# A change to a kernel

A Trainium2 kernel in Tile for eight cores. Each change is traced through the code before it is run; then its result is given, and at the end why.

## The inputs

From the reference program:

~~~python
kernel_name = 'mk_prb_d1_jaxref_r4_0970cb'
_drawn_inputs = setup_float32
def setup_float32(seed: int=0):
    np.random.seed(seed)
    _w = jnp.asarray
    def _L0_attn_setup():
        import jax, jax.numpy as jnp
        import numpy as np
        B, L, D = (2, 512, 256)
        H, HD = (16, 64)
        LD = 64
        key = jax.random.key(0)
        ks = jax.random.split(key, 6)
        s = lambda fan_in: 1.0 / np.sqrt(fan_in)
        x_bld = jax.random.normal(ks[0], (B, L, D), dtype=jnp.float32)
        Wq = jax.random.normal(ks[1], (D, H, HD), dtype=jnp.float32) * s(D)
        Wkv_down = jax.random.normal(ks[2], (D, LD), dtype=jnp.float32) * s(D)
        Wk_up = jax.random.normal(ks[3], (LD, H, HD), dtype=jnp.float32) * s(LD)
        Wv_up = jax.random.normal(ks[4], (LD, H, HD), dtype=jnp.float32) * s(LD)
        Wout = jax.random.normal(ks[5], (H, HD, D), dtype=jnp.float32) * s(H * HD)
        return {'x_bld': x_bld, 'Wq': Wq, 'Wkv_down': Wkv_down, 'Wk_up': Wk_up, 'Wv_up': Wv_up, 'Wout': Wout}
    _L0_attn_in = _L0_attn_setup()
    def _L0_ffn_setup():
        import jax, jax.numpy as jnp
        import numpy as np
        D_MODEL = 256
        key = jax.random.key(0)
        k_x, k_w, k_a1, k_a2 = jax.random.split(key, 4)
        x = jax.random.normal(k_x, (4, 512, D_MODEL), dtype=jnp.float32)
        weight = jax.random.normal(k_w, (D_MODEL, D_MODEL), dtype=jnp.float32) * 0.02
        aux_weight1 = jax.random.normal(k_a1, (D_MODEL, D_MODEL), dtype=jnp.float32) * 0.02
        aux_weight2 = jax.random.normal(k_a2, (D_MODEL, D_MODEL), dtype=jnp.float32) * 0.02
        bias = jnp.zeros((D_MODEL,), dtype=jnp.float32)
        return {'x': x, 'weight': weight, 'aux_weight1': aux_weight1, 'aux_weight2': aux_weight2, 'bias': bias}
    _L0_ffn_in = _L0_ffn_setup()
    _d = {'L0_attn_x_bld': _L0_attn_in['x_bld'], 'L0_attn_Wq': _L0_attn_in['Wq'], 'L0_attn_Wkv_down': _L0_attn_in['Wkv_down'], 'L0_attn_Wk_up': _L0_attn_in['Wk_up'], 'L0_attn_Wv_up': _L0_attn_in['Wv_up'], 'L0_attn_Wout': _L0_attn_in['Wout'], 'L0_ffn_weight': _L0_ffn_in['weight'], 'L0_ffn_aux_weight1': _L0_ffn_in['aux_weight1'], 'L0_ffn_aux_weight2': _L0_ffn_in['aux_weight2'], 'L0_ffn_bias': _L0_ffn_in['bias']}
    _x0 = _d['L0_attn_x_bld']
    _d['L0_attn_x_bld'] = jax.random.normal(jax.random.fold_in(jax.random.key(0), 1), (8, 1024, 256), dtype=_x0.dtype)
    del _x0
    return _d
def setup_float32(seed=0):
    import zlib
    import numpy as np
    out = dict(_drawn_inputs(seed))
    spreads = {'L0_ffn_bias': (0.0, 0.1)}
    factors = {}
    for name, (base, spread) in spreads.items():
        noise = np.random.default_rng([zlib.crc32(name.encode()), seed]).standard_normal(out[name].shape)
        drawn = base * np.exp(spread * noise) if base else spread * noise
        out[name] = jnp.asarray(drawn.astype(out[name].dtype))
    for name, factor in factors.items():
        out[name] = (out[name] * factor).astype(out[name].dtype)
    return out
def setup_inputs():
    return {k: jnp.asarray(v).astype(jnp.bfloat16) for k, v in setup_float32(0).items()}
~~~

## The kernel

This version passes the check below.

~~~python
import concourse.tile as tile
from concourse import bass, mybir
from concourse.libnrt import PhysicalAddress
from concourse.replica_groups import get_dma_mask_from_physical, logical_to_physical_core_id
BF = mybir.dt.bfloat16
F32 = mybir.dt.float32
ACT = mybir.ActivationFunctionType
ALU = mybir.AluOpType
ET = mybir.EngineType
NC = 4
ORDER = (0, 3, 2, 1)
LAST = ORDER[-1]
def input_shard_spec():
    return {"L0_attn_x_bld": (("core_a", "core_b", "hbm"), None, None)}
def kernel(tc, ins, outs):
    nc = tc.nc
    x = ins["L0_attn_x_bld"]
    out = outs[0]
    with (
        tc.sbuf_pool(name="const", bufs=1) as cp,
        tc.sbuf_pool(name="work", bufs=2) as wp,
        tc.sbuf_pool(name="pp", bufs=8) as pp,
        tc.psum_pool(name="ps", bufs=2) as sps,
        tc.psum_pool(name="po", bufs=2) as ops,
        tc.psum_pool(name="pm", bufs=2) as mps,
    ):
        recv = cp.tile([128, 8, 8, 256], BF, name="recv")
        with tc.collective(replica_groups=[list(range(8))], shared_outs=[recv[:]], sems=NC + 1) as cc:
            with tc.manual_schedule(engines={ET.PE, ET.Activation, ET.DVE, ET.Pool}):
                body(tc, nc, cc, ins, x, out, recv, cp, wp, pp, sps, ops, mps)
def body(tc, nc, cc, ins, x, out, recv, cp, wp, pp, sps, ops, mps):
    warm = cp.tile([128, 512], BF, name="warm")
    nc.vector.memset(warm[:], 0.0)
    x_sb = cp.tile([128, 8, 256], BF, name="x_sb")
    xr = x[0].rearrange("(t p) d -> p t d", p=128)
    kv_sb = cp.tile([128, 1024], BF, name="kv_sb")
    wq_sb = cp.tile([128, 2, 1024], BF, name="wq_sb")
    wqr = ins["L0_attn_Wq"].rearrange("(c p) h k -> p c (h k)", p=128)
    wd_sb = cp.tile([128, 2, 2, 64], BF, name="wd_sb")
    wdr = ins["L0_attn_Wkv_down"].rearrange("(c p) l -> p c l", p=128)
    wo_sb = cp.tile([128, 8, 256], BF, name="wo_sb")
    w1_sb = cp.tile([128, 2, 256], BF, name="w1_sb")
    w2_sb = cp.tile([128, 2, 256], BF, name="w2_sb")
    w3_sb = cp.tile([128, 2, 256], BF, name="w3_sb")
    bias_sb = cp.tile([128, 256], BF, name="bias_sb")
    ident = cp.tile([128, 128], BF, name="ident")
    nc.sync.dma_start(out=x_sb[:, 0:2, :], in_=xr[:, 0:2, :])
    nc.scalar.dma_start(out=kv_sb[0:64, :], in_=ins["L0_attn_Wk_up"].rearrange("c h k -> c (h k)"))
    nc.sync.dma_start(out=wq_sb[:, :, 0:512], in_=wqr[:, :, 0:512])
    nc.scalar.dma_start(out=kv_sb[64:128, :], in_=ins["L0_attn_Wv_up"].rearrange("c h k -> c (h k)"))
    nc.sync.dma_start(out=x_sb[:, 2:4, :], in_=xr[:, 2:4, :])
    nc.scalar.dma_start(out=wd_sb[:, :, 0, :], in_=wdr)
    nc.sync.dma_start(out=wq_sb[:, :, 512:1024], in_=wqr[:, :, 512:1024])
    nc.sync.dma_start(out=x_sb[:, 4:6, :], in_=xr[:, 4:6, :])
    nc.sync.dma_start(out=x_sb[:, 6:8, :], in_=xr[:, 6:8, :])
    nc.sync.dma_start(out=wo_sb[:], in_=ins["L0_attn_Wout"].rearrange("(j s) k o -> (s k) j o", s=2))
    nc.sync.dma_start(out=w1_sb[:], in_=ins["L0_ffn_weight"].rearrange("(c p) o -> p c o", p=128))
    nc.sync.dma_start(out=w2_sb[:], in_=ins["L0_ffn_aux_weight1"].rearrange("(c p) o -> p c o", p=128))
    nc.sync.dma_start(out=w3_sb[:], in_=ins["L0_ffn_aux_weight2"].rearrange("(c p) o -> p c o", p=128))
    nc.sync.dma_start(out=bias_sb[:], in_=ins["L0_ffn_bias"][None, :].to_broadcast([128, 256]))
    nhalf = cp.tile([128, 2], F32, name="nhalf")
    nc.gpsimd.memset(nhalf[:], -0.5)
    nc.gpsimd.memset(ident[:], 1.0)
    nc.gpsimd.affine_select(out=ident[:], in_=ident[:], pattern=[[-1, 128]], compare_op=ALU.is_equal,
                            fill=0.0, base=0, channel_multiplier=1)
    wkbd = cp.tile([128, 8, 128], BF, name="wkbd")
    wvbd = cp.tile([128, 8, 128], BF, name="wvbd")
    nc.vector.memset(wkbd[:], 0.0)
    nc.vector.memset(wvbd[:], 0.0)
    lat_aug = cp.tile([128, 8, 65], BF, name="lat_aug")
    nc.vector.memset(lat_aug[:, :, 64:65], 1.0)
    flip = [0]
    def stage(shape, dt):
        flip[0] += 1
        if flip[0] % 2:
            return mps.tile(shape, dt, name="m")
        return ops.tile(shape, dt, name="o")
    def misc(shape, dt):
        return mps.tile(shape, dt, name="m")
    st = cp.tile([128, 8, 6], F32, name="st")
    mv = cp.tile([128, 8, 2], F32, name="mv")
    rstd = cp.tile([128, 8, 1], F32, name="rstd")
    xn = cp.tile([128, 8, 256], BF, name="xn")
    xnT = cp.tile([128, 2, 1024], BF, name="xnT")
    def ln_stats(i):
        for t in (2 * i, 2 * i + 1):
            nc.vector.bn_stats(out=st[:, t, :], in_=x_sb[:, t, :])
            nc.vector.bn_aggr(out=mv[:, t, :], in_=st[:, t, :])
        t2 = slice(2 * i, 2 * i + 2)
        nc.gpsimd.tensor_scalar_add(rstd[:, t2, :], mv[:, t2, 1:2], 1e-5)
        nc.gpsimd.tensor_tensor(out=rstd[:, t2, :], in0=rstd[:, t2, :], in1=nhalf[:, :, None], op=ALU.pow)
    def ln_norm(i, eng):
        for t in (2 * i, 2 * i + 1):
            eng.tensor_scalar(out=xn[:, t, :], in0=x_sb[:, t, :], scalar1=mv[:, t, 0:1],
                              scalar2=rstd[:, t, :], op0=ALU.subtract, op1=ALU.mult)
    def evac(eng, out_, in_):
        if eng == "A":
            nc.scalar.copy(out=out_, in_=in_)
        else:
            nc.vector.tensor_copy(out=out_, in_=in_)
    def xn_t(i, alloc, eng):
        pt = alloc([128, 2, 2, 128], BF)
        for c in range(2):
            for k in range(2):
                nc.tensor.transpose(pt[:, c, k, :], xn[:, 2 * i + k, c * 128:(c + 1) * 128], ident[:])
        evac(eng, xnT[:, :, i * 256:(i + 1) * 256], pt[:].rearrange("p c k q -> p c (k q)"))
    wqT = cp.tile([128, 8, 2, 128], BF, name="wqT")
    wqk = cp.tile([128, 2, 8, 128], BF, name="wqk")
    wvo = cp.tile([128, 8, 256], BF, name="wvo")
    w12T = cp.tile([128, 2, 256], BF, name="w12T")
    w1T = cp.tile([128, 2, 256], BF, name="w1T")
    wf = cp.tile([128, 2, 256], BF, name="wf")
    xf = cp.tile([128, 8, 256], F32, name="xf")
    def kv_t(dst, col, js, alloc, engs):
        pt = alloc([128, 4, 128], BF)
        for i, j in enumerate(js):
            nc.tensor.transpose(pt[:, i, :], kv_sb[:, j * 128:(j + 1) * 128], ident[:])
        for s in range(2):
            h = slice(s * 64, s * 64 + 64)
            evac(engs[s], dst[h, js[0]:js[-1] + 1, h], pt[h, :, col:col + 64])
    def wq_t(jj, alloc, eng):
        pt = alloc([128, 2, 2, 128], BF)
        for k in range(2):
            for c in range(2):
                nc.tensor.transpose(pt[:, k, c, :], wq_sb[:, c, (2 * jj + k) * 128:(2 * jj + k + 1) * 128], ident[:])
        evac(eng, wqT[:, 2 * jj:2 * jj + 2].rearrange("p a b c -> p (a b c)"), pt[:].rearrange("p a b c -> p (a b c)"))
    def wqk_mm(half, c, alloc, eng):
        pw = alloc([128, 4, 128], F32)
        for i in range(4):
            j = 4 * half + i
            nc.tensor.matmul(pw[:, i, :], lhsT=wqT[:, j, c, :], rhs=wkbd[:, j, :], start=True, stop=True)
        evac(eng, wqk[:, c, 4 * half:4 * half + 4, :], pw[:])
    latT = cp.tile([128, 1024], BF, name="latT")
    def lat(i, alloc, engs):
        pl = alloc([128, 384], F32)
        q = slice(i * 256, i * 256 + 256)
        for c in range(2):
            nc.tensor.matmul(pl[:, 0:256], lhsT=wd_sb[:, c, :, :].rearrange("p a l -> p (a l)"),
                             rhs=xnT[:, c, q], start=(c == 0), stop=(c == 1))
        for k in range(2):
            t = 2 * i + k
            for c in range(2):
                nc.tensor.matmul(pl[:, 256 + 64 * k:320 + 64 * k], lhsT=xnT[:, c, t * 128:(t + 1) * 128],
                                 rhs=wd_sb[:, c, 0, :], start=(c == 0), stop=(c == 1))
        evac(engs[0], latT[:, q], pl[:, 0:256])
        evac(engs[1], lat_aug[:, 2 * i:2 * i + 2, 0:64], pl[:, 256:384].rearrange("p (a b) -> p a b", a=2))
    def wvo_mm(i, eng="D"):
        pw = misc([128, 2, 256], F32)
        for k in range(2):
            nc.tensor.matmul(pw[:, k, :], lhsT=wvbd[:, 2 * i + k, :], rhs=wo_sb[:, 2 * i + k, :], start=True, stop=True)
        evac(eng, wvo[:, 2 * i:2 * i + 2], pw[:])
    def w1_t():
        pt = misc([128, 2, 2, 128], BF)
        for c in range(2):
            for k in range(2):
                nc.tensor.transpose(pt[:, k, c, :], w1_sb[:, c, k * 128:(k + 1) * 128], ident[:])
        nc.vector.tensor_copy(out=w1T[:].rearrange("p a b -> p (a b)"), in_=pt[:].rearrange("p a b c -> p (a b c)"))
    def wf_mm(dst, lh, rh):
        pw = misc([128, 2, 256], F32)
        for m in range(2):
            for c in range(2):
                nc.tensor.matmul(pw[:, m, :], lhsT=lh[:, c, m * 128:(m + 1) * 128], rhs=rh[:, c, :],
                                 start=(c == 0), stop=(c == 1))
        nc.vector.tensor_copy(out=dst[:], in_=pw[:])
    hbs = {}
    def ffn_a(i):
        pf = misc([128, 2, 256], F32)
        for k in range(2):
            for c in range(2):
                t = 2 * i + k
                nc.tensor.matmul(pf[:, k, :], lhsT=xnT[:, c, t * 128:(t + 1) * 128], rhs=wf[:, c, :],
                                 start=(c == 0), stop=(c == 1))
        hbs[i] = wp.tile([128, 2, 256], F32, name="hb")
        nc.vector.tensor_add(hbs[i][:], pf[:], bias_sb[:, None, :].to_broadcast([128, 2, 256]))
    def ffn_b(i):
        nc.scalar.activation(out=hbs[i][:], in_=hbs[i][:], func=ACT.Tanh)
        nc.gpsimd.tensor_add(xf[:, 2 * i:2 * i + 2, :], hbs[i][:], x_sb[:, 2 * i:2 * i + 2, :])
    qT = cp.tile([128, NC, 8, 256], BF, name="qT")
    def qproj(c, j, eng="D", alloc=misc):
        pq = alloc([128, 256], F32)
        for k in range(2):
            nc.tensor.matmul(pq[:], lhsT=wqk[:, k, j, :], rhs=xnT[:, k, c * 256:(c + 1) * 256],
                             start=(k == 0), stop=(k == 1))
        evac(eng, qT[:, c, j, :], pq[:])
    rall = cp.tile([128, NC, 8, 2, 2], F32, name="rall")
    outt = cp.tile([128, NC, 2, 256], BF, name="outt")
    ons = {c: cp.tile([128, 2, 8, 128], BF, name=f"on{c}") for c in range(NC)}
    oTs = {c: cp.tile([128, 8, 256], BF, name=f"oT{c}") for c in range(NC)}
    def y_half(c, qb):
        py = misc([128, 256], F32)
        for j in range(8):
            nc.tensor.matmul(py[:], lhsT=oTs[c][:, j, qb * 128:(qb + 1) * 128], rhs=wvo[:, j, :],
                             start=(j == 0), stop=(j == 7))
        nc.vector.tensor_add(outt[:, c, qb], py[:], xf[:, 2 * c + qb, :])
    def send(ci, c, tt):
        lo, hi = tt[0] - 2 * c, tt[-1] - 2 * c + 1
        for arm in tc.SwitchCoreId([ET.Pool, ET.SP], n=128):
            me = arm.logical % 8
            base = arm.logical - me
            dst = logical_to_physical_core_id(base, arm.node_id_4)
            dpa = PhysicalAddress.from_phys(dst, node_id=arm.node_id_4)
            if me == 0:
                orr = out.rearrange("b (t p) d -> p b t d", p=128)
                nc.sync.dma_start(out=orr[:, 0, tt[0]:tt[-1] + 1, :], in_=outt[:, c, lo:hi])
            else:
                mask = get_dma_mask_from_physical(arm.pa.phys, dst)
                cc.remote_dma(recv[:, me, tt[0]:tt[-1] + 1, :], outt[:, c, lo:hi], remote_sem=cc.sems[ci],
                              pid=dpa.pnc, routing_id=dpa.rid, dma_engine_mask=mask)
    def receive(ci, tt, engs):
        for arm in tc.SwitchCoreId([ET.Pool, ET.SP, ET.Activation], n=128):
            me = arm.logical % 8
            base = arm.logical - me
            dst = logical_to_physical_core_id(base, arm.node_id_4)
            if me == 0:
                cc.wait_entry_barrier(synchronizes=[recv[:]])
                inc = 0
                for r in range(1, 8):
                    p = logical_to_physical_core_id(base + r, arm.node_id_4)
                    inc += bin(get_dma_mask_from_physical(p, dst)).count("1")
                cc.wait_inc(cc.sems[ci], inc, acquire=[recv[:]])
                orr = out.rearrange("b (t p) d -> p b t d", p=128)
                for i, t in enumerate(tt):
                    engs[i].dma_start(out=orr[:, 1:8, t, :], in_=recv[:, 1:8, t, :])
    def s_part(c, j, g):
        sp = sps.tile([128, 2, 512], F32, name="s")
        pt = pp.tile([128, 2, 512], BF, name="pt")
        if g < c:
            blocks = [(2 * g, 0, 0), (2 * g + 1, 256, 0)]
            w = 512
        else:
            blocks = [(2 * c, 0, 0), (2 * c + 1, 256, 128)]
            w = 384
        for kb, col, q0 in blocks:
            for s in range(2):
                h = slice(s * 64, s * 64 + 64)
                nc.tensor.matmul(sp[:, s, col:col + 256 - q0], lhsT=latT[h, kb * 128:(kb + 1) * 128],
                                 rhs=qT[h, c, j, q0:256], start=True, stop=True)
        nc.scalar.activation(out=pt[:, :, 0:w], in_=sp[:, :, 0:w], func=ACT.Exp, scale=0.125)
        if g == c:
            v = pt[:].rearrange("p s (b q) -> p s b q", b=2)[:, :, :, 0:128]
            nc.gpsimd.affine_select(out=v, in_=v, pattern=[[0, 2], [0, 2], [1, 128]], compare_op=ALU.is_ge,
                                    fill=0.0, base=0, channel_multiplier=-1)
        return pt, blocks
    pos = {}
    seen = {}
    def pv_part(c, j, pt, blocks):
        first = (c, j) not in pos
        if first:
            pos[c, j] = ops.tile([128, 2, 2, 65], F32, name="o")
            seen[c, j] = 0
        po = pos[c, j]
        for kb, col, q0 in blocks:
            for qb in range(q0 // 128, 2):
                for s in range(2):
                    o = col + qb * 128 - q0
                    nc.tensor.matmul(po[:, qb, s, :], lhsT=pt[:, s, o:o + 128], rhs=lat_aug[:, kb, :],
                                     start=first, stop=True, skip_group_check=True)
                    first = False
        seen[c, j] += 1
        if seen[c, j] == c + 1:
            nc.vector.reciprocal(out=rall[:, c, j], in_=po[:, :, :, 64])
            nc.vector.tensor_mul(ons[c][:, :, j, :].rearrange("p b (s k) -> p b s k", s=2), po[:, :, :, 0:64],
                                 rall[:, c, j][:, :, :, None].to_broadcast([128, 2, 2, 64]))
            return True
        return False
    def tr(c, j):
        pt = misc([128, 2, 128], BF)
        for qb in range(2):
            nc.tensor.transpose(pt[:, qb, :], ons[c][:, qb, j, :], ident[:])
        nc.vector.tensor_copy(out=oTs[c][:, j, :], in_=pt[:].rearrange("p a b -> p (a b)"))
    ws = sps.tile([128, 2, 512], F32, name="s")
    for _ in range(6):
        nc.tensor.matmul(ws[:, 0, :], lhsT=warm[:, 0:128], rhs=warm[:], start=True, stop=True)
    ln_stats(0)
    ln_norm(0, nc.vector)
    kv_t(wkbd, 0, [0, 1, 2, 3], stage, "AA")
    kv_t(wkbd, 0, [4, 5, 6, 7], stage, "AA")
    xn_t(0, stage, "D")
    nc.gpsimd.tensor_copy(out=wd_sb[:, :, 1, :], in_=wd_sb[:, :, 0, :])
    wq_t(0, stage, "A")
    wq_t(1, stage, "D")
    lat(0, stage, "DD")
    wqk_mm(0, 0, stage, "A")
    wqk_mm(0, 1, stage, "D")
    wq_t(2, stage, "A")
    wq_t(3, stage, "A")
    for j in range(4):
        qproj(0, j, "AD"[j % 2], stage)
    for i in (1, 2, 3):
        ln_stats(i)
        ln_norm(i, nc.gpsimd)
    G = []
    for c in ORDER:
        for j in range(8):
            G += [(c, j, g) for g in [c] + list(range(c))]
    B = [G[i:i + 2] for i in range(0, len(G), 2)]
    nb = len(B)
    first_b = {}
    last_b = {}
    for b, gs in enumerate(B):
        for (c, j, g) in gs:
            first_b.setdefault((c, j), b)
            last_b[c, j] = b
    fill = {}
    def at(b, *fs):
        fill.setdefault(b, []).extend(fs)
    def L(f, *a):
        return lambda: f(*a)
    at(0, L(wqk_mm, 1, 0, misc, "A"), L(wqk_mm, 1, 1, misc, "D"), L(xn_t, 1, misc, "D"))
    at(1, *[L(qproj, 0, j, "AD"[j % 2]) for j in range(4, 8)])
    at(1, L(xn_t, 2, misc, "D"))
    at(2, L(xn_t, 3, misc, "D"), L(lat, 1, misc, "DD"), L(lat, 2, misc, "DD"), L(lat, 3, misc, "DD"))
    at(3, *[L(qproj, 3, j, "AD"[j % 2]) for j in range(0, 4)])
    at(4, L(qproj, 3, 4), L(qproj, 3, 5))
    at(5, L(qproj, 3, 6), L(qproj, 3, 7))
    b = 6
    at(b, L(kv_t, wvbd, 64, [0, 1, 2, 3], misc, "DD"))
    at(b + 1, L(kv_t, wvbd, 64, [4, 5, 6, 7], misc, "DD"))
    at(b + 2, L(wvo_mm, 0), L(w1_t))
    at(b + 3, L(wvo_mm, 1), L(wf_mm, w12T, w2_sb, w1T))
    at(b + 4, L(wvo_mm, 2), L(wf_mm, wf, w12T, w3_sb))
    at(b + 5, L(wvo_mm, 3))
    for i in range(4):
        at(b + 6 + 2 * i, L(ffn_a, i))
        at(b + 7 + 2 * i, L(ffn_b, i))
    for k in range(2, NC):
        c = ORDER[k]
        b0, b1 = first_b[ORDER[k - 1], 0], first_b[c, 0]
        for j in range(8):
            at(b1 - 8 + j, L(qproj, c, j))
    yb = {}
    yb[ORDER[0]] = b + 9
    for k in range(1, NC - 1):
        yb[ORDER[k]] = last_b[ORDER[k], 7] + 4
    for k in range(NC - 1):
        c = ORDER[k]
        at(yb[c], L(y_half, c, 0))
        at(yb[c] + 1, L(y_half, c, 1))
        at(yb[c] + 3, L(send, k, c, (2 * c, 2 * c + 1)))
        at(yb[c] + 7, L(receive, k, (2 * c, 2 * c + 1), (nc.sync, nc.sync)))
    ylast = {}
    def y_last(j):
        if j == 0:
            ylast[0] = misc([128, 2, 256], F32)
        for qb in range(2):
            nc.tensor.matmul(ylast[0][:, qb, :], lhsT=oTs[LAST][:, j, qb * 128:(qb + 1) * 128], rhs=wvo[:, j, :],
                             start=(j == 0 and qb == 0), stop=(j == 7), skip_group_check=True)
    pend = {}
    t1, t2, y1, y2 = [], [], [], []
    b = 0
    while b < nb or pend or t1 or t2 or y1 or y2:
        if b < nb:
            pend[b] = [(g, s_part(*g)) for g in B[b]]
        done = []
        for (g, (pt, blocks)) in sorted(pend.pop(b - 1, []), key=lambda z: (z[0][1], z[0][2] == z[0][0])):
            if pv_part(g[0], g[1], pt, blocks):
                done.append(g[:2])
        for (c, j) in t1:
            tr(c, j)
            if c == LAST:
                y1.append(j)
        t1 = done
        for j in y2:
            y_last(j)
        y2, y1 = y1, []
        for f in fill.pop(b, []):
            f()
        b += 1
    assert not fill, fill
    c = LAST
    for qb in range(2):
        nc.vector.tensor_add(outt[:, c, qb], ylast[0][:, qb, :], xf[:, 2 * c + qb, :])
        send(NC - 1 + qb, c, (2 * c + qb,))
    receive(NC - 1, (2 * c,), (nc.sync,))
    receive(NC, (2 * c + 1,), (nc.scalar,))
~~~

## The check

Each version is built for the chip and then run in the instruction-level simulator with its race detector on. The run must end, and the outputs must be finite and agree with the reference within bounds. A version can fail by a data race, a semaphore race, a deadlock, NaN or inf, wrong values, a read of memory that it has not written, or a refusal by the build. The simulator fills memory that was never written with NaN and refuses most reads of bytes that still belong to an earlier tile. Tile gives a tile its slot at its first write; tiles of one tag take their slots in the order in which the code first writes them, while other ready work may be reordered; a deadlock over slots is found when the kernel is built. The race detector takes semaphore waits and drains, with what follows from them, as order. Queue order serves between TensorE's matmuls and transposes, except in the row-tile case below; on another engine it does not order a compute instruction's write after an earlier compute instruction's read, whatever the distance. It also counts as data races, when nothing orders them, two engines on one PSUM bank and 32-partition quadrant, reads included; two matmuls from different row tiles of one tiling mode into one bank and quadrant; and two Pool instructions in which different Q7 cores both read or both write the same 16 partitions, the cores being counted from each operand's start partition. A wait on an engine's compute instruction covers its earlier compute instructions. Most reads of SBUF or PSUM bytes last written under another tensor's name are refused, padding included.

## Change 1, to the kernel above

~~~diff
--- before.py
+++ after.py
@@ -20,9 +20,9 @@
         tc.sbuf_pool(name="const", bufs=1) as cp,
         tc.sbuf_pool(name="work", bufs=2) as wp,
         tc.sbuf_pool(name="pp", bufs=8) as pp,
-        tc.psum_pool(name="ps", bufs=2) as sps,
-        tc.psum_pool(name="po", bufs=2) as ops,
-        tc.psum_pool(name="pm", bufs=2) as mps,
+        tc.psum_pool(name="ps", bufs=1) as sps,
+        tc.psum_pool(name="po", bufs=1) as ops,
+        tc.psum_pool(name="pm", bufs=1) as mps,
     ):
         recv = cp.tile([128, 8, 8, 256], BF, name="recv")
         with tc.collective(replica_groups=[list(range(8))], shared_outs=[recv[:]], sems=NC + 1) as cc:
@@ -72,9 +72,11 @@
     flip = [0]
     def stage(shape, dt):
         flip[0] += 1
-        if flip[0] % 2:
-            return mps.tile(shape, dt, name="m")
-        return ops.tile(shape, dt, name="o")
+        n = ("m", "s0", "o", "s1", "s2")[flip[0] % 5]
+        return {"m": mps, "o": ops}.get(n, sps).tile(shape, dt, name=n)
+    def stage2(shape, dt):
+        flip[0] += 1
+        return (mps, sps)[flip[0] % 2].tile(shape, dt, name=("m", "s2")[flip[0] % 2])
     def misc(shape, dt):
         return mps.tile(shape, dt, name="m")
     st = cp.tile([128, 8, 6], F32, name="st")
@@ -177,11 +179,12 @@
         nc.gpsimd.tensor_add(xf[:, 2 * i:2 * i + 2, :], hbs[i][:], x_sb[:, 2 * i:2 * i + 2, :])
     qT = cp.tile([128, NC, 8, 256], BF, name="qT")
     def qproj(c, j, eng="D", alloc=misc):
-        pq = alloc([128, 256], F32)
-        for k in range(2):
-            nc.tensor.matmul(pq[:], lhsT=wqk[:, k, j, :], rhs=xnT[:, k, c * 256:(c + 1) * 256],
-                             start=(k == 0), stop=(k == 1))
-        evac(eng, qT[:, c, j, :], pq[:])
+        pq = alloc([128, 2, 256], F32)
+        for i in range(2):
+            for k in range(2):
+                nc.tensor.matmul(pq[:, i, :], lhsT=wqk[:, k, j + i, :], rhs=xnT[:, k, c * 256:(c + 1) * 256],
+                                 start=(k == 0), stop=(k == 1))
+        evac(eng, qT[:, c, j:j + 2, :], pq[:])
     rall = cp.tile([128, NC, 8, 2, 2], F32, name="rall")
     outt = cp.tile([128, NC, 2, 256], BF, name="outt")
     ons = {c: cp.tile([128, 2, 8, 128], BF, name=f"on{c}") for c in range(NC)}
@@ -221,8 +224,11 @@
                 orr = out.rearrange("b (t p) d -> p b t d", p=128)
                 for i, t in enumerate(tt):
                     engs[i].dma_start(out=orr[:, 1:8, t, :], in_=recv[:, 1:8, t, :])
+    sflip = [0]
     def s_part(c, j, g):
-        sp = sps.tile([128, 2, 512], F32, name="s")
+        sflip[0] += 1
+        n = sflip[0] % (2 if c in (ORDER[0], LAST) else 3)
+        sp = sps.tile([128, 2, 512], F32, name=f"s{n}")
         pt = pp.tile([128, 2, 512], BF, name="pt")
         if g < c:
             blocks = [(2 * g, 0, 0), (2 * g + 1, 256, 0)]
@@ -263,13 +269,15 @@
                                  rall[:, c, j][:, :, :, None].to_broadcast([128, 2, 2, 64]))
             return True
         return False
-    def tr(c, j):
-        pt = misc([128, 2, 128], BF)
-        for qb in range(2):
-            nc.tensor.transpose(pt[:, qb, :], ons[c][:, qb, j, :], ident[:])
-        nc.vector.tensor_copy(out=oTs[c][:, j, :], in_=pt[:].rearrange("p a b -> p (a b)"))
-    ws = sps.tile([128, 2, 512], F32, name="s")
-    for _ in range(6):
+    def tr(items):
+        pt = misc([128, len(items), 2, 128], BF)
+        for i, (c, j) in enumerate(items):
+            for qb in range(2):
+                nc.tensor.transpose(pt[:, i, qb, :], ons[c][:, qb, j, :], ident[:])
+        for i, (c, j) in enumerate(items):
+            nc.vector.tensor_copy(out=oTs[c][:, j, :], in_=pt[:, i].rearrange("p a b -> p (a b)"))
+    ws = sps.tile([128, 2, 512], F32, name="s2")
+    for _ in range(7):
         nc.tensor.matmul(ws[:, 0, :], lhsT=warm[:, 0:128], rhs=warm[:], start=True, stop=True)
     ln_stats(0)
     ln_norm(0, nc.vector)
@@ -279,91 +287,86 @@
     nc.gpsimd.tensor_copy(out=wd_sb[:, :, 1, :], in_=wd_sb[:, :, 0, :])
     wq_t(0, stage, "A")
     wq_t(1, stage, "D")
-    lat(0, stage, "DD")
+    ln_stats(1)
     wqk_mm(0, 0, stage, "A")
     wqk_mm(0, 1, stage, "D")
+    lat(0, stage, "DD")
     wq_t(2, stage, "A")
     wq_t(3, stage, "A")
-    for j in range(4):
-        qproj(0, j, "AD"[j % 2], stage)
-    for i in (1, 2, 3):
-        ln_stats(i)
-        ln_norm(i, nc.gpsimd)
+    qproj(0, 0, "D", stage)
+    ln_norm(1, nc.vector)
+    qproj(0, 2, "A", stage)
+    ln_stats(2)
+    ln_norm(2, nc.vector)
     G = []
     for c in ORDER:
         for j in range(8):
             G += [(c, j, g) for g in [c] + list(range(c))]
     B = [G[i:i + 2] for i in range(0, len(G), 2)]
     nb = len(B)
-    first_b = {}
-    last_b = {}
-    for b, gs in enumerate(B):
-        for (c, j, g) in gs:
-            first_b.setdefault((c, j), b)
-            last_b[c, j] = b
+    start = {c: min(b for b in range(nb) if any(g[0] == c for g in B[b])) for c in ORDER}
     fill = {}
     def at(b, *fs):
         fill.setdefault(b, []).extend(fs)
     def L(f, *a):
         return lambda: f(*a)
-    at(0, L(wqk_mm, 1, 0, misc, "A"), L(wqk_mm, 1, 1, misc, "D"), L(xn_t, 1, misc, "D"))
-    at(1, *[L(qproj, 0, j, "AD"[j % 2]) for j in range(4, 8)])
-    at(1, L(xn_t, 2, misc, "D"))
-    at(2, L(xn_t, 3, misc, "D"), L(lat, 1, misc, "DD"), L(lat, 2, misc, "DD"), L(lat, 3, misc, "DD"))
-    at(3, *[L(qproj, 3, j, "AD"[j % 2]) for j in range(0, 4)])
-    at(4, L(qproj, 3, 4), L(qproj, 3, 5))
-    at(5, L(qproj, 3, 6), L(qproj, 3, 7))
-    b = 6
-    at(b, L(kv_t, wvbd, 64, [0, 1, 2, 3], misc, "DD"))
-    at(b + 1, L(kv_t, wvbd, 64, [4, 5, 6, 7], misc, "DD"))
-    at(b + 2, L(wvo_mm, 0), L(w1_t))
-    at(b + 3, L(wvo_mm, 1), L(wf_mm, w12T, w2_sb, w1T))
-    at(b + 4, L(wvo_mm, 2), L(wf_mm, wf, w12T, w3_sb))
-    at(b + 5, L(wvo_mm, 3))
-    for i in range(4):
-        at(b + 6 + 2 * i, L(ffn_a, i))
-        at(b + 7 + 2 * i, L(ffn_b, i))
-    for k in range(2, NC):
-        c = ORDER[k]
-        b0, b1 = first_b[ORDER[k - 1], 0], first_b[c, 0]
-        for j in range(8):
-            at(b1 - 8 + j, L(qproj, c, j))
-    yb = {}
-    yb[ORDER[0]] = b + 9
-    for k in range(1, NC - 1):
-        yb[ORDER[k]] = last_b[ORDER[k], 7] + 4
+    def spread(b0, b1, fs):
+        for i, f in enumerate(fs):
+            at(b0 + (i * (b1 - b0)) // len(fs), f)
+    def late_ln(i):
+        ln_stats(i)
+        ln_norm(i, nc.vector)
+    at(0, L(wqk_mm, 1, 0, stage2, "A"), L(wqk_mm, 1, 1, stage2, "D"), L(xn_t, 1, stage2, "D"), L(late_ln, 3))
+    at(1, L(qproj, 0, 4, "A", stage2), L(qproj, 0, 6, "D", stage2), L(xn_t, 2, stage2, "A"), L(lat, 1, stage2, "DD"))
+    at(2, L(xn_t, 3, stage2, "A"), L(lat, 2, stage2, "DD"))
+    at(3, L(lat, 3, stage2, "DD"), L(qproj, 3, 0, "A", stage2), L(qproj, 3, 2, "D"))
+    c1, c2, c3 = (start[c] for c in ORDER[1:])
+    at(c1, L(qproj, 3, 4))
+    at(c1 + 1, L(qproj, 3, 6))
+    spread(c1 + 2, c2, [L(kv_t, wvbd, 64, [0, 1, 2, 3], misc, "DD"), L(kv_t, wvbd, 64, [4, 5, 6, 7], misc, "DD"),
+                        L(wvo_mm, 0), L(w1_t), L(wvo_mm, 1), L(wf_mm, w12T, w2_sb, w1T), L(wvo_mm, 2),
+                        L(wf_mm, wf, w12T, w3_sb), L(wvo_mm, 3)] + [L(qproj, ORDER[2], j) for j in (0, 2, 4, 6)]
+           + [L(ffn_a, 0)])
+    at(c2, L(ffn_b, 0))
+    spread(c2, c3, [L(ffn_a, 3), L(y_half, ORDER[0], 0), L(ffn_b, 3), L(y_half, ORDER[0], 1), L(y_half, ORDER[1], 0),
+                    L(y_half, ORDER[1], 1)]
+           + [L(qproj, ORDER[3], j) for j in (0, 2, 4, 6)] + [L(ffn_a, 2), L(ffn_a, 1), L(ffn_b, 2)])
+    at(c3, L(ffn_b, 1))
+    at(c3 + 2, L(y_half, ORDER[2], 0))
+    at(c3 + 4, L(y_half, ORDER[2], 1))
+    yb = [c2, c2 + 5, c3 + 2]
     for k in range(NC - 1):
         c = ORDER[k]
-        at(yb[c], L(y_half, c, 0))
-        at(yb[c] + 1, L(y_half, c, 1))
-        at(yb[c] + 3, L(send, k, c, (2 * c, 2 * c + 1)))
-        at(yb[c] + 7, L(receive, k, (2 * c, 2 * c + 1), (nc.sync, nc.sync)))
+        at(yb[k] + 4, L(send, k, c, (2 * c, 2 * c + 1)))
+        at(yb[k] + 8, L(receive, k, (2 * c, 2 * c + 1), (nc.sync, nc.sync)))
     ylast = {}
     def y_last(j):
         if j == 0:
-            ylast[0] = misc([128, 2, 256], F32)
+            ylast[0] = sps.tile([128, 2, 256], F32, name="s2")
         for qb in range(2):
             nc.tensor.matmul(ylast[0][:, qb, :], lhsT=oTs[LAST][:, j, qb * 128:(qb + 1) * 128], rhs=wvo[:, j, :],
                              start=(j == 0 and qb == 0), stop=(j == 7), skip_group_check=True)
     pend = {}
-    t1, t2, y1, y2 = [], [], [], []
+    done, ys = [], []
     b = 0
-    while b < nb or pend or t1 or t2 or y1 or y2:
+    while b < nb or pend or done or ys:
         if b < nb:
             pend[b] = [(g, s_part(*g)) for g in B[b]]
-        done = []
-        for (g, (pt, blocks)) in sorted(pend.pop(b - 1, []), key=lambda z: (z[0][1], z[0][2] == z[0][0])):
+        for j in ys:
+            y_last(j)
+        ys = []
+        fl = fill.pop(b, [])
+        if done:
+            tr(done)
+            ys = [j for (c, j) in done if c == LAST]
+            done = []
+        pv = sorted(pend.pop(b - 1, []), key=lambda z: (z[0][1], z[0][2] == z[0][0]))
+        for i, (g, (pt, blocks)) in enumerate(pv):
             if pv_part(g[0], g[1], pt, blocks):
                 done.append(g[:2])
-        for (c, j) in t1:
-            tr(c, j)
-            if c == LAST:
-                y1.append(j)
-        t1 = done
-        for j in y2:
-            y_last(j)
-        y2, y1 = y1, []
-        for f in fill.pop(b, []):
+            if i == 0 and len(fl) > 1:
+                fl.pop(0)()
+        for f in fl:
             f()
         b += 1
     assert not fill, fill
~~~

### Trace

1. Hunks in order.
 - PSUM pools: `ps`, `po`, `pm` go from `bufs=2` to `bufs=1`.
 - `stage` rotates over tags m, s0, o, s1, s2. `stage2` alternates m and s2.
 - `qproj` makes two head pairs in one `[128, 2, 256]` F32 tile and evacuates to `qT[:, c, j:j + 2, :]`.
 - `s_part` names its tile s0/s1, or s0/s1/s2 when c is 3 or 2.
 - `tr` takes a list and uses one m tile for it. `ws` moves to s2 with 7 matmuls.
 - Preamble: LayerNorm moves to DVE, `lat(0)` comes after `wqk_mm`, and `qproj` is called at j=0 and j=2.
 - Fill table rewritten with `start`, `spread` and `late_ln`; `ylast` goes to s2. The main loop is reordered and one fill is slipped between two `pv_part` calls.

2. PSUM space. `sp` is 2·512·4 = 4096 bytes, two banks. Three tags at `bufs=1` give 6 banks, m gives 1 and o gives 1, total 8 of 8. Small stage tiles in s0 use only the first bank of a slot sized to the largest tile of its tag. The m and o tiles are at most 2048 bytes (`[128, 2, 256]` F32). It fits exactly.

3. Does the stage rotation match tag to pool? flip=1 gives s0 (kv_t), 2 o (kv_t), 3 s1 (xn_t), 4 s2 (wq_t 0), 5 m (wq_t 1), 6 s0, 7 o (wqk_mm), 8 s1 (lat), 9 s2, 10 m, 11 s0 (qproj 0), 12 o (qproj 2). Then `stage2` at 13 gives `sps` with "s2", and at 14 `mps` with "m". Each function evacuates its tile before the next of that tag is written. `ws` in s2 has no reader, and flip=4 transposes write there next. Both are TensorE on the full 128 rows, so the queue orders them.

4. Can one slot per tag deadlock? For o: G has 8 groups for c=0, 32 for 3, 24 for 2, 16 for 1, so `nb` = 40 and starts are 0, 4, 20, 32; no batch mixes two c. For c=2 the second batch is (2,0,1),(2,1,2). The sort by j puts (2,0,1) first; `seen` reaches 3, and reciprocal and multiply are coded before the first write for (2,1). Thus one o tile is open at a time. For m, every user writes and evacuates within its own call. The fill popped between two `pv_part` calls never takes o. Each wait therefore points back in program order.

5. s2 over time. In c=0, `s_part` uses only s0 and s1, while `stage2` uses s2 in batches 0 to 3. In c=3, sflip=9 gives s0, 10 s1, 11 s2; the fills of batch 3 are coded earlier. In c=2 the same rotation runs. In c=1 only s0 and s1 are taken, so `ylast` may hold s2 from b=35 to the end. Exp follows its matmuls immediately in `s_part`, so no s tile is held. At most four `pt` tiles are live against `bufs=8`.

6. Accumulation bits in the new `qproj`. For i=0, k=0 starts and k=1 adds; then i=1 starts and clears the bank's bits. By the Trainium skill's PSUM page, first_mm clears bits and not data, and group 0 is already complete. For `ylast`, only j=0, qb=0 starts, so qb=1 overwrites on clear bits. Both are sound. The row-half matmuls of `s_part` still go to bank s each, so two row tiles do not meet in one bank.

7. Are operands written before they are read?
 - `wqk_mm(0,*)` needs wqT 0 to 3, from wq_t 0 and 1. `wqk_mm(1,*)` at b=0 needs wqT 4 to 7, done in the preamble.
 - Batch 0 reads qT j=0,1; batch 1 reads j=2,3; batch 2 reads 4,5 and batch 3 reads 6,7, from fills at b=1.
 - xn chunk 1 is normalized and transposed by b=0; chunk 2 is transposed at b=1; chunk 3 by `late_ln(3)` at b=0 and `xn_t(3)` at b=2.
 - `lat` 1, 2, 3 run at b=1, 2, 3, each after its transpose. Batch 4 reads latT chunks 3 and 0 and qT[3] j=0, with `qproj(3,0)` at b=3. `qproj(3,4)` at b=4 precedes batch 12.

8. Spread by hand. From 6 to 20 there are 14 items, one each: kv_t at 6 and 7, wvo 0 at 8, w1_t at 9, wvo 1 at 10, w12T at 11, wvo 2 at 12, wf at 13, wvo 3 at 14, qproj(2) at 15 to 18, ffn_a(0) at 19. From 20 to 32 there are 13 items: ffn_a(3) and y(0,0) at 20, ffn_b(3) at 21, y(0,1) at 22, y(3,0) at 23, y(3,1) at 24, qproj(1) at 25 to 28, ffn_a(2) at 29, ffn_a(1) at 30, ffn_b(2) at 31. At 20 `ffn_b(0)` is first in the list and precedes y(0,0). At 32 comes `ffn_b(1)`. The two hb slots hold (0,3), then (2,1), each pair closed in time.

9. Does each y read complete oT? For c=3 the last batch is 19, PV at 20, tr at 21, y at 23. For c=2: 31, 32, 33, and y at 34 and 36. For c=1: batch 39, PV at 40, tr at 41, y_last at 42. xf chunks are written before each: chunk 3 at 21, chunk 2 at 31, chunk 1 at 32.

10. Sends and receives. `yb` = 20, 25, 34. Sends are at 24, 29, 38, after the halves at 22, 24, 36. Receives are at 28, 33, 42. Does b=42 run? After b=41 `ys` is non-empty, so it does, and `assert not fill` holds. Semaphores stay one per send, 0 to 4; only core 0 waits for arrivals on them. No count changes.

11. Engines. Pool loses the normalization and gains nothing in PSUM. DVE `tensor_scalar` with two F32 pointer scalars starts at partition 0 everywhere. `tr` writes all transposes before the copies, and the copies are DVE only; its tile is at most 1024 bytes. Evacuations of one tile stay on one engine. Tile's tracking orders PE against readers by bank.

12. Weighing. No fault emerged. The riskiest access is the held `ylast` in s2, closed by `2 if c in (ORDER[0], LAST) else 3`; next is the single o slot, closed by the sort and the finishing multiply before the next first write. The forecast is a pass, with residual doubt over the exactly full PSUM.

Verdict before the run: it passes the check (chance of passing: 88 in 100).

### Result

The version passed the check.

## Why change 1 passed

A near version read memory that it had not written, or went out of bounds:

~~~text
concourse.bass_interp.WorkerFailure: Worker process crashed during simulation: 1 (exit code 1), 2 (exit code 1), 3 (exit code 1), 4 (exit code 1), 5 (exit code 1), 6 (exit code 1), 7 (exit code 1), 8 (exit code 1)
Worker 1 raised RuntimeError: Attempt to read data for sbuf tensor xf_165 (id: 33) accessed memory that's uninitialized
(The other workers' errors are in this exception's `raised`, and on stderr.)
~~~

From that version to this one:

~~~diff
--- before.py
+++ after.py
@@ -328,7 +328,7 @@
                         L(wf_mm, wf, w12T, w3_sb), L(wvo_mm, 3)] + [L(qproj, ORDER[2], j) for j in (0, 2, 4, 6)]
            + [L(ffn_a, 0)])
-    at(c2 + 1, L(ffn_b, 0))
-    spread(c2, c3, [L(y_half, ORDER[0], 0), L(y_half, ORDER[0], 1), L(ffn_a, 3), L(y_half, ORDER[1], 0),
-                    L(ffn_b, 3), L(y_half, ORDER[1], 1)]
+    at(c2, L(ffn_b, 0))
+    spread(c2, c3, [L(ffn_a, 3), L(y_half, ORDER[0], 0), L(ffn_b, 3), L(y_half, ORDER[0], 1), L(y_half, ORDER[1], 0),
+                    L(y_half, ORDER[1], 1)]
            + [L(qproj, ORDER[3], j) for j in (0, 2, 4, 6)] + [L(ffn_a, 2), L(ffn_a, 1), L(ffn_b, 2)])
     at(c3, L(ffn_b, 1))
~~~

The place where the near version broke was the read of `xf` in `y_half`, `nc.vector.tensor_add(outt[:, c, qb], py[:], xf[:, 2 * c + qb, :])`. `xf` is a const tile written only by `ffn_b`, so the code must place `ffn_b(c)` ahead of `y_half(c, …)`. Starts are 0, 4, 20 and 32, so `c2` is 20 and `c3` is 32.

Here `at(c2, L(ffn_b, 0))` comes first in batch 20's list, ahead of `y_half(0, 0)`, and the loop keeps list order. `ffn_b(3)` is at 21, before `y_half(3, 0)` at 23; `ffn_b(2)` at 31 and `ffn_b(1)` at 32 precede the y of chunk 2 (34) and the final adds.

The near version had `at(c2 + 1, L(ffn_b, 0))` while both `y_half(0, …)` fell in 20, and `y_half(3, 0)` in 22 ahead of `ffn_b(3)` in 23. Here Tile makes the read depend only on writes that stand before it in code order. The message refuses an uninitialized read of `xf_165`; in code order the first such read is in `y_half(0, 0)`, ahead of `ffn_b(0)`. The check fails a read of memory that the version has not written, and the message reports such a read. In the kernel before change 1 `ffn_b(0)` stood at 13, and `yb[ORDER[0]] = b + 9` put y at 15.

The trace in hindsight. The forecast was right. No step that decides the result is false; step 1's "LayerNorm moves to DVE" holds only for the normalization, since `ln_stats` keeps its two `nc.gpsimd` calls on `rstd`. Steps 8 and 9 decided it: step 8 places `ffn_b(0)` first in batch 20 and `ffn_b(3)` at 21, step 9 sets the y halves of chunks 3 and 2 and the last one behind their `xf` chunks. The recount agrees: 14 items over 6 to 19, 13 over 20 to 31, sends at 24, 29 and 38, receives at 28, 33 and 42. Step 12 ranks `ylast` and the o slot as riskiest and leaves out `xf`, whose order the near version broke. The pass settles in the build and simulator the doubt over 8 of 8 PSUM banks and over deadlock with one slot per tag; nothing here ran on a chip.

To carry over. When a fill schedule is rewritten with computed batch numbers, list the batch and list position of each producer and each consumer of a once-written tile, here `ffn_b` and `y_half` on `xf`, and check that each producer comes first.
